# A change to a kernel

A Trainium2 kernel in raw Bass. Each change is traced through the code before it is run; then its result is given, and at the end why.

## The inputs

From the reference program:

~~~python
kernel_name = 'mk_seq_postln_d1_jaxref_r8_e3c83c'
~~~

The reference program's inputs, by name, type and shape:

~~~text
L0_attn_hidden_states: float32 [8, 512, 256]
L0_attn_W_qkvz: float32 [256, 12288]
L0_attn_W_ba: float32 [256, 64]
L0_attn_conv_weight: float32 [8192, 4]
L0_attn_A_log: float32 [32]
L0_attn_dt_bias: float32 [32]
L0_attn_norm_weight: float32 [128]
L0_attn_W_out: float32 [4096, 256]
L0_ffn_W_up: float32 [1024, 256]
L0_ffn_W_gate: float32 [1024, 256]
L0_ffn_W_down: float32 [256, 1024]
~~~

## The kernel

This version passes the check below. Parts that the changes do not touch are left out, as marked.

~~~python
import numpy as np
import concourse.bass as bass
from concourse import mybir
from contextlib import ExitStack
B, S, H = 8, 512, 256
NK, R, D = 16, 2, 128
NV = NK * R
KT = H // 128
C = 128
NC = S // C
NB = B * NC
NU = NC * R
TAPS = 4
WCOL = 2 * D + 2 * R * D
ITS = NK * B
LEVELS = 6
E = 1024
# ... lines 18 to 24 left out
ds = bass.ds
class Signal:
    def __init__(self, nc, ctx, name, per=1):
        self.sem, self.per = ctx.enter_context(nc.semaphore(name)), per
    def at(self, it, n):
        return it * self.per + n
    def wait(self, engine, it, n):
        if isinstance(it, int) and it < 0:
            return
        engine.wait_ge(self.sem, self.at(it, n))
def build(nc, io):
    with ExitStack() as ctx:
        def sb(name, shape, dt=f32):
            return ctx.enter_context(nc.sbuf_tensor(name, shape, dt))
# ... lines 39 to 42 left out
        with ExitStack() as attention:
            def sa(name, shape, dt=f32):
                return attention.enter_context(nc.sbuf_tensor(name, shape, dt))
# ... lines 46 to 48 left out
            m["rows_dram"] = nc.dram_tensor("rows_scratch", (ITS, 2, 3, R, S), bf16, kind="Internal").ap()
# ... lines 50 to 52 left out
def gates(nc, io, m):
    yacc, ident, wout, vec, cw, rows_dram = (m[k] for k in ("yacc", "ident", "wout", "vec", "cw", "rows_dram"))
    with ExitStack() as ctx:
        def sb(name, shape, dt=f32):
            return ctx.enter_context(nc.sbuf_tensor(name, shape, dt))
        def signal(name, per=1):
            return Signal(nc, ctx, name, per)
        wba = sb("wba", [128, KT, 2 * NV])
        xb = [sb(f"gxb{p}", [128, KT, S]) for p in range(2)]
# ... lines 62 to 79 left out
        parts = sb("parts", [128, NB, 2, 3, NV], bf16)
# ... lines 81 to 85 left out
        x_in = [signal(f"g_x_in{p}", 16) for p in range(2)]
# ... lines 87 to 89 left out
        turn_mm, turn_out, chain = signal("g_turn_mm"), signal("g_turn_out"), signal("g_chain")
# ... lines 91 to 115 left out
        def _(sp):
            for dst, src in loads[:FIRST]:
                sp.dma_start(dst, src).then_inc(consts_in.sem, 16)
            def load(b, p):
                ba_mm.wait(sp, b - 1, 0)
                sp.dma_start(xb[p][:, :, :], io["xT"][ds(b, 1), :, :, :].rearrange("a k p n -> p (a k) n")).then_inc(x_in[p].sem, 16)
# ... lines 122 to 126 left out
            for dst, src in loads[FIRST:]:
                sp.dma_start(dst, src).then_inc(more_in.sem, 16)
            rows_to_dram(sp, 0)
            for w in range(2):
                sp.wait_ge(rows_out[w].sem, 3 * B * 16)
            sp.wait_ge(more_in.sem, 16 * (len(loads) - FIRST))
        @block.tensor
        def _(pe):
            pe.wait_ge(consts_in.sem, LOADED)
            def project(b, p):
                pe.wait_ge(x_in[p].sem, x_in[p].at(b // 2, 16))
# ... lines 138 to 155 left out
            for g in range(NTURN):
# ... lines 157 to 163 left out
                last.then_inc(turn_mm.sem, 1)
        @block.scalar
        def _(act):
# ... lines 167 to 172 left out
            for g in range(NTURN):
                w, n0 = g // (NTURN // 2), g % (NTURN // 2) * 4
                act.wait_ge(turn_mm.sem, g + 1)
# ... lines 176 to 187 left out
        def _(ve):
# ... lines 189 to 196 left out
            def take(b):
                ve.wait_ge(ba_mm.sem, ba_mm.at(b, 1))
                nc.vector.tensor_copy(ba[:, ds(b * NC, NC), :, :].rearrange("p n a h -> p (n a h)"),
                                      pz[:, 0:NC * 2 * NV]).then_inc(ba_out.sem, 1)
            take(0)
            with ve.Fori(1, B) as b:
                take(b)
            ve.wait_ge(ba_out.sem, B)
# ... lines 205 to 232 left out
            link(nc.vector.scalar_tensor_tensor(out=hj[:, :, :], in0=sp_[:, :, 0, :], scalar=-1.0, in1=gs[:, :, :],
                                                op0=ALU.mult, op1=ALU.subtract))
            nc.vector.tensor_tensor(dl[:, :, :], hj[:, :, :], gl[:, :, :], ALU.add).then_inc(dl_ready.sem, 1)
            for w, src in enumerate((hj, gs)):
                link(nc.vector.tensor_copy(parts[:, :, w, 0, :], src[:, :, :]))
                link(nc.vector.tensor_tensor(r1[:, :, :], src[:, :, :], parts[:, :, w, 0, :], ALU.subtract))
                link(nc.vector.tensor_copy(parts[:, :, w, 1, :], r1[:, :, :]))
                link(nc.vector.tensor_tensor(r1[:, :, :], r1[:, :, :], parts[:, :, w, 1, :], ALU.subtract))
                nc.vector.tensor_copy(parts[:, :, w, 2, :], r1[:, :, :]).then_inc(parts_ready.sem, 1)
# ... lines 242 to 245 left out
def delta_rule(nc, io, m):
    yacc, ident, wout, vec, cw, rows_dram = (m[k] for k in ("yacc", "ident", "wout", "vec", "cw", "rows_dram"))
    with ExitStack() as ctx:
        def sb(name, shape, dt=f32):
            return ctx.enter_context(nc.sbuf_tensor(name, shape, dt))
        def signal(name, per=1):
            return Signal(nc, ctx, name, per)
        ident16 = sb("ident16", [128, 128], f16)
        identb = sb("identb", [128, 128], bf16)
        ident_esc = sb("ident_esc", [128, 128])
        neg = sb("neg", [128, 4, 128], bf16)
# ... lines 257 to 270 stand in the diff
        tokn = [sb(f"tokn{c}", [128, NC, D]) for c in range(2)]
        kq = [sb(f"kq{p}", [128, NC, 2, C]) for p in range(2)]
        vt = [sb(f"vt{p}", [128, NC, R, D]) for p in range(2)]
        zs = [sb(f"zs{p}", [128, NC, R, D]) for p in range(2)]
        kw = [sb(f"kw{p}", [128, NC, R, D]) for p in range(2)]
# ... lines 276 to 284 left out
        attn = [sb(f"attn{p}", [128, NU, C]) for p in range(2)]
        st = sb("st", [128, R, D])
        res = sb("res", [128, R, D])
        yb = sb("yb", [128, R, D])
        qe = sb("qe", [128, R, D])
        xo = sb("xo", [128, NC, R, D])
        rs = sb("rs", [128, NU])
        rse = sb("rse", [128, NU])
        rr = sb("rr", [128, NU])
# ... lines 294 to 299 stand in the diff
            return 6 * (c // 2) + 5 + c % 2
        def four(bank):
            return bank[:, :].rearrange("p (n c) -> p n c", n=4)
        def group(t, g):
            return t[:, 4 * g:4 * g + 4, :]
# ... lines 305 to 312 stand in the diff
        gram_mm, decay_mm, decay_ready, attn_ready, sys_ready, sys_diag, sys_rounded = (
            signal(n, 2) for n in ("gram_mm", "decay_mm", "decay_ready", "attn_ready", "sys_ready", "sys_diag", "sys_rounded"))
        u_first, t_first_mm, p_mm, p_ready, t_mm, u_mm = signal("u_first", 2), signal("t_first_mm", 2), signal("p_mm", 12), signal("p_ready", 12), signal("t_mm", 12), signal("u_mm", 12)
        u_ready = [signal(f"u_ready{g}", LEVELS) for g in range(2)]
        t_ready = [signal(f"t_ready{g}", LEVELS + 1) for g in range(2)]
        low_ready, resid_mm, resid_ready, fix_mm, inv_ready = (signal(n, 2) for n in ("low_ready", "resid_mm", "resid_ready", "fix_mm", "inv_ready"))
        ks_mm, qs_mm, res_ready, y_mm, y_ready, upd_mm, intra_mm, qe_ready, st_ready, o_ready = (
            signal(*a) for a in (("ks_mm", 3), ("qs_mm", 3), ("res_ready", 4), ("y_mm", 4), ("y_ready", 4), ("upd_mm", 3),
                                 ("intra_mm", 4), ("qe_ready", 3), ("st_ready", 3), ("o_ready", 4)))
        gated, o_squares, o_eps, o_rnorm, o_normed, o_turn_mm, xt_ready, out_mm, added = (
            signal(n, 2) for n in ("gated", "o_squares", "o_eps", "o_rnorm", "o_normed", "o_turn_mm", "xt_ready", "out_mm", "added"))
# ... lines 324 to 330 stand in the diff
            sp.dma_start(masks[:, :, :], io["masks"]).then_inc(consts_in.sem, 16)
# ... lines 332 to 346 stand in the diff
            with sp.Fori(1, ITS // 2) as j:
                load(2 * j, 0)
                load(2 * j + 1, 1)
        def late(*names):
            return [("late", *name) for name in names]
        def early(*names):
            return [("early", *name) for name in names]
        def back(*names):
            return [("back", *name) for name in names]
        g0, g1 = 0, 1
        K, Q, V0, V1 = range(4)
        def level(l, *between):
            chain = l < NC
            return (late(("p_mm", l)) + (back(("qs_mm", l)) if l and chain else []) + (back(("y", l), ("y_copy", l)) if chain else [])
                    + (back(("q_part", l)) if l and chain else []) + late(("p", l), ("ut_mm", 2 * l)) + (back(("update_mm", l)) if l < NC - 1 else [])
                    + late(("ut_mm", 2 * l + 1)) + (back(("intra_mm", l)) if chain else []) + sum(between, []) + late(("ut", l))
# ... lines 363 to 369 stand in the diff
            + back(("o_turn", g0), ("x_copy", g0)) + late(("p_mm", 5)) + early(("project", Q)) + late(("p", 5), ("ut_mm", 10), ("ut_mm", 11))
            + early(("tap", Q), ("conv", 0)) + late(("ut", 5)) + back(("o_square", g1), ("o_rnorm", g1)) + early(("conv", 1), ("project", V0))
            + late(("resid_mm", g0), ("resid_mm", g1), ("resid", g0), ("resid", g1)) + back(("out_mm", g0)) + early(("conv", 2), ("tap", V0)) + back(("o_norm", g1), ("added", g0))
            + early(("silu", K), ("silu", Q)) + late(("fix_mm", g0), ("fix_mm", g1), ("fix", g0), ("fix", g1)) + early(("project", V1))
            + early(("tap", V1), ("turn", K), ("turn", Q), ("squares", K), ("squares", Q), ("conv", 3), ("project_z", g0), ("project_z", g1))
            + early(("rnorm", K), ("rnorm", Q), ("conv", 4), ("normed", K), ("normed", Q), ("conv", 5)) + back(("o_turn", g1))
            + early(("z", g0), ("z", g1), ("back", K), ("kq", K), ("back", Q), ("kq", Q), ("kw", 0)) + back(("x_copy", g1))
            + early(("gram", g0), ("gram", g1)) + early(("silu", V0), ("silu", V1), ("system", g0), ("diagonal", g0), ("system", g1), ("diagonal", g1))
            + early(("turn", V0), ("turn", V1), ("rounded", g0), ("rounded", g1), ("vt", 0), ("vt", 1), ("attn", g0), ("u_first", g0), ("u_first", g1), ("attn", g1))
            + back(("out_mm", g1)) + early(("t_first", g0), ("t_first", g1)) + back(("added", g1))
        )
        LAST = ITS - 1
        def steps(engine, **parts):
            def step(s, p, streams=("late", "early", "back")):
                at = {"late": (s, p), "early": (s + 1, 1 - p), "back": (s - 1, 1 - p)}
                for stream, stage, n in ORDER:
                    if stream in streams and stage in parts:
                        parts[stage](*at[stream], n)
            step(-1, 1, ("early",))
            step(0, 0, ("late", "early"))
            step(1, 1)
            with engine.Fori(1, ITS // 2 - 1) as j:
                step(2 * j, 0)
                step(2 * j + 1, 1)
            step(LAST - 1, 0)
            step(LAST, 1, ("late", "back"))
            step(LAST + 1, 0, ("back",))
        proj_bank = (pb[0], pb[1], pb[2], pa[0], pa[2], pa[1])
        turn_bank = (pb[0], pb[1], pa[3], pb[2])
        def more(b):
            return not (isinstance(b, int) and b == LAST)
# ... lines 401 to 410 stand in the diff
                if c == V0:
# ... lines 412 to 428 stand in the diff
                if c == V0:
                    inv_ready.wait(pe, a - 1, 2)
                for n in range(NC):
                    last = nc.tensor.transpose(turn_bank[c][:, n * C:(n + 1) * C], conv[c][:, n * C:(n + 1) * C], ident[:, :])
                last.then_inc(turn_mm.sem, 1)
            def back_turn(a, p, c):
                pe.wait_ge(normed.sem, normed.at(a, c + 1))
                for n in range(NC):
                    last = nc.tensor.transpose(turn_bank[c][:, n * C:(n + 1) * C], tokn[c][:, n, :], ident[:, :])
                last.then_inc(back_mm.sem, 1)
            def gram(a, p, g):
# ... lines 440 to 443 left out
                    pe.wait_ge(z_ready.sem, z_ready.at(a, 2))
                for n in range(2):
                    nn = 2 * g + n
                    last = nc.tensor.matmul(pa[g][:, n * 2 * C:(n + 1) * 2 * C], kq[p][:, nn, 0, :],
                                            kq[p][:, nn, :, :], start=True, stop=True)
# ... lines 449 to 455 stand in the diff
                nc.tensor.matmul(pb[3][:, :], identb[:, :], neg[:, :, :].rearrange("p u c -> p (u c)"),
                                 start=True, stop=True)
# ... lines 458 to 465 stand in the diff
                pe.wait_ge(u_first.sem, u_first.at(a, g + 1))
                if g == 0:
                    pe.wait_ge(attn_ready.sem, attn_ready.at(a, 1))
                else:
# ... lines 470 to 498 left out
            def resid_product(a, p, g):
# ... lines 500 to 502 left out
                for u in range(4):
                    for part in range(2):
                        last = nc.tensor.matmul(pa[2 * g][:, u * C:(u + 1) * C], (a16, a_low)[part][:, 4 * g + u, :],
                                                t16_[:, 4 * g + u, :], start=(part == 0), stop=(part == 1))
# ... lines 507 to 513 left out
            def keys_state(b, p, n):
                pe.wait_ge(st_ready.sem, st_ready.at(b, n))
                pe.wait_ge(y_ready.sem, y_ready.at(b, n))
                nc.tensor.matmul(pb[0][:, 0:R * D], kq[p][:, n, 0, :], st[:, :, :], start=True, stop=True)\
                    .then_inc(ks_mm.sem, 1)
            def queries_state(b, p, n):
                pe.wait_ge(st_ready.sem, st_ready.at(b, n))
                pe.wait_ge(o_ready.sem, o_ready.at(b, n))
                nc.tensor.matmul(pb[1][:, 0:R * D], kq[p][:, n, 1, :], st[:, :, :], start=True, stop=True)\
                    .then_inc(qs_mm.sem, 1)
            def y(b, p, n):
# ... lines 525 to 529 left out
                for h in range(R):
                    last = nc.tensor.matmul(pb[0][:, h * D:(h + 1) * D], u32[p][:, unit(n, h), :], res[:, h, :],
                                            start=True, stop=True)
                last.then_inc(y_mm.sem, 1)
            def update_product(b, p, n):
                pe.wait_ge(y_ready.sem, y_ready.at(b, n + 1))
                if n == 0:
                    pe.wait_ge(kw_ready.sem, kw_ready.at(b, 2))
# ... lines 538 to 541 left out
                for h in range(R):
                    last = nc.tensor.matmul(pb[2][:, h * D:(h + 1) * D], kw[p][:, n, h, :], yb[:, h, :],
                                            start=True, stop=True)
                last.then_inc(upd_mm.sem, 1)
            def intra_product(b, p, n):
# ... lines 547 to 553 left out
                for h in range(R):
                    last = nc.tensor.matmul(pb[1][:, h * D:(h + 1) * D], attn[p][:, unit(n, h), :], yb[:, h, :],
                                            start=True, stop=True)
                last.then_inc(intra_mm.sem, 1)
            def o_turn(b, p, g):
# ... lines 559 to 565 left out
                for u in range(4):
                    last = nc.tensor.transpose(pb[3][:, u * C:(u + 1) * C], xo[:, 2 * g + u // R, u % R, :], ident[:, :])
                last.then_inc(o_turn_mm.sem, 1)
            def out_product(b, p, g):
                pe.wait_ge(xt_ready.sem, xt_ready.at(b, g + 1))
                for i in range(2):
                    for h in range(R):
                        last = nc.tensor.matmul(pb[3][:, i * H:(i + 1) * H], xt[:, unit(2 * g + i, h), :],
                                                wout[:, ds((b // B) * R + h, 1), :].rearrange("p a n -> p (a n)"),
                                                start=(h == 0), stop=(h == R - 1))
                last.then_inc(out_mm.sem, 1)
            steps(pe, project=project, project_z=project_z, turn=turn, back=back_turn, gram=gram, decay_mm=decay_product,
                  t_first=t_first, p_mm=p_product, ut_mm=ut_product, resid_mm=resid_product, fix_mm=fix_product,
                  ks_mm=keys_state, qs_mm=queries_state, y=y, update_mm=update_product, intra_mm=intra_product, o_turn=o_turn,
                  out_mm=out_product)
        @block.scalar
        def _(act):
            act.wait_ge(made.sem, made.at(0, MADE))
            def tap(a, p, c):
                if c == K:
                    act.wait_ge(small_ready.sem, small_ready.at(a, 1))
                act.wait_ge(proj_mm.sem, proj_mm.at(a, c + 1))
                turn_mm.wait(act, a - 1, c + 1)
                nc.scalar.activation(conv[c][:, :], proj_bank[c][:, :], ACT.Copy,
                                     scale=cws[p][:, c * TAPS + 3:c * TAPS + 4]).then_inc(tap_first.sem, 1)
            def silu(a, p, c):
                act.wait_ge(tapped.sem, tapped.at(a, convolved(c)))
                nc.scalar.activation(conv[c][:, :], conv[c][:, :], ACT.Silu).then_inc(silued.sem, 1)
            def z(a, p, g):
                act.wait_ge(proj_mm.sem, proj_mm.at(a, 5 + g))
                gated.wait(act, a - 2, 2)
# ... lines 597 to 605 stand in the diff
                act.wait_ge(turn_mm.sem, turn_mm.at(a, h + 3))
                res_ready.wait(act, a - 2, NC)
                nc.scalar.activation(vt[p][:, :, h, :], four(turn_bank[V0 + h]), ACT.Copy).then_inc(vt_ready.sem, 1)
            def keys_queries(a, p, c):
                act.wait_ge(back_mm.sem, back_mm.at(a, c + 1))
                qs_mm.wait(act, a - 2, 3)
                nc.scalar.activation(kq[p][:, :, c, :], four(turn_bank[c]), ACT.Copy).then_inc(kq_ready.sem, 1)
            def decay(a, p, g):
                act.wait_ge(decay_mm.sem, decay_mm.at(a, g + 1))
                attn_ready.wait(act, a - 1, 2)
                nc.scalar.activation(group(et, g), four(pb[3]), ACT.Exp).then_inc(decay_ready.sem, 1)
# ... lines 617 to 619 left out
            def t_first(a, p, g):
# ... lines 621 to 632 left out
            def y_copy(b, p, n):
# ... lines 634 to 638 left out
                nc.scalar.activation(yb[:, :, :], pb[0][:, 0:R * D].rearrange("p (h d) -> p h d", h=R), ACT.Copy)\
                    .then_inc(y_ready.sem, 1)
            def q_part(b, p, n):
                act.wait_ge(qs_mm.sem, qs_mm.at(b, n))
                act.wait_ge(o_ready.sem, o_ready.at(b, n))
                for h in range(R):
                    last = nc.scalar.activation(qe[:, h, :], pb[1][:, h * D:(h + 1) * D], ACT.Copy,
# ... lines 646 to 654 stand in the diff
                act.wait_ge(o_turn_mm.sem, o_turn_mm.at(b, g + 1))
                nc.scalar.activation(group(xt, g), four(pb[3]), ACT.Copy).then_inc(xt_ready.sem, 1)
            steps(act, tap=tap, silu=silu, z=z, squares=norm_squares, vt=values, kq=keys_queries, decay=decay,
# ... lines 658 to 666 stand in the diff
            ve.wait_ge(consts_in.sem, consts_in.at(0, 16 * NCONST))
# ... lines 668 to 673 stand in the diff
                    if back == 1:
                        ve.wait_ge(tap_first.sem, tap_first.at(a, c + 1))
                    else:
                        ve.wait_ge(tapped.sem, tapped.at(a, 6 * part + 2 * (back - 2) + (c % 2) + 1))
                    nc.vector.scalar_tensor_tensor(
                        out=conv[c][:, back:S], in0=proj_bank[c][:, 0:S - back],
                        scalar=cws[p][:, c * TAPS + 3 - back:c * TAPS + 4 - back], in1=conv[c][:, back:S],
                        op0=ALU.mult, op1=ALU.add).then_inc(tapped.sem, 1)
            def norm(a, p, c):
                ve.wait_ge(rnorm.sem, rnorm.at(a, c + 1))
                if c == K:
                    kw_ready.wait(ve, a - 1, 2)
                nc.vector.tensor_tensor(tokn[c][:, :, :], four(turn_bank[c]),
                                        rn[:, c, :, None].broadcast_to([128, NC, C]), ALU.mult).then_inc(normed.sem, 1)
            def by_decay(out, g, which):
                grams = pa[g][:, :].rearrange("p (n w c) -> p n w c", n=2, w=2)
                return nc.vector.tensor_tensor(group(out, g).rearrange("p (n h) c -> p n h c", h=R), per_head(grams[:, :, which, :]),
                                               group(et, g).rearrange("p (n h) c -> p n h c", h=R), ALU.mult)
            def system(a, p, g):
# ... lines 693 to 695 left out
            def attention(a, p, g):
                intra_mm.wait(ve, a - 2, NC)
                by_decay(attn[p], g, 1).then_inc(attn_ready.sem, 1)
            def first(a, p, g):
                ve.wait_ge(sys_rounded.sem, sys_rounded.at(a, g + 1))
                nc.vector.tensor_tensor(group(u16_, g), group(a16, g),
                                        mask2[:, None, :].broadcast_to([128, 4, C]), ALU.mult).then_inc(u_first.sem, 1)
            def t_first(a, p, g):
# ... lines 704 to 707 left out
            def factor(a, p, l):
# ... lines 709 to 726 left out
            def residual(b, p, n):
# ... lines 728 to 733 left out
                for h in range(R):
                    last = nc.vector.scalar_tensor_tensor(out=res[:, h, :], in0=pb[0][:, h * D:(h + 1) * D],
                                                          scalar=small[p][:, n, 0, h:h + 1], in1=vt[p][:, n, h, :],
                                                          op0=ALU.mult, op1=ALU.subtract)
# ... lines 738 to 741 left out
            def state(b, p, n):
                ve.wait_ge(upd_mm.sem, upd_mm.at(b, n + 1))
                if n == 0:
                    nc.vector.tensor_copy(st[:, :, :].rearrange("p h d -> p (h d)"), pb[2][:, 0:R * D]).then_inc(st_ready.sem, 1)
                else:
                    ve.wait_ge(st_ready.sem, st_ready.at(b, n))
                    for h in range(R):
                        last = nc.vector.scalar_tensor_tensor(out=st[:, h, :], in0=st[:, h, :],
                                                              scalar=small[p][:, n, 2, h:h + 1],
                                                              in1=pb[2][:, h * D:(h + 1) * D],
                                                              op0=ALU.mult, op1=ALU.add)
                    last.then_inc(st_ready.sem, 1)
            def output(b, p, n):
                ve.wait_ge(intra_mm.sem, intra_mm.at(b, n + 1))
                if n == 0:
                    o_turn_mm.wait(ve, b - 1, 2)
                    nc.vector.tensor_copy(xo[:, 0, :, :].rearrange("p h d -> p (h d)"), pb[1][:, 0:R * D]).then_inc(o_ready.sem, 1)
                else:
                    ve.wait_ge(qe_ready.sem, qe_ready.at(b, n))
                    nc.vector.tensor_tensor(xo[:, n, :, :], qe[:, :, :], pb[1][:, 0:R * D].rearrange("p (h d) -> p h d", h=R),
                                            ALU.add).then_inc(o_ready.sem, 1)
            def o_norm(b, p, g):
                ve.wait_ge(o_rnorm.sem, o_rnorm.at(b, g + 1))
                x = xo[:, 2 * g:2 * g + 2, :, :].rearrange("p n h d -> p (n h) d")
                nc.vector.tensor_tensor(x, x, rr[:, 4 * g:4 * g + 4, None].broadcast_to([128, 4, D]), ALU.mult)\
                    .then_inc(o_normed.sem, 1)
            def add(b, p, g):
                ve.wait_ge(out_mm.sem, out_mm.at(b, g + 1))
                y = yacc[:, ds((b % B) * NC + 2 * g, 2), :]
# ... lines 771 to 777 stand in the diff
            pool.wait_ge(made.sem, made.at(0, 1))
            for q in range(LEVELS):
                nc.gpsimd.tensor_copy(pl[q][:, :, :], ident[:, None, :].broadcast_to([128, NU, C])).then_inc(preset.sem, 1)
            def factors(a, p, _):
                qe_ready.wait(pool, a - 2, 3)
# ... lines 783 to 785 left out
                nc.gpsimd.tensor_copy(cws[p][:, :], cw[:, ds(a // B, 1), :].rearrange("p a n -> p (a n)"))
                nc.gpsimd.tensor_copy(small[p][:, :, :, :].rearrange("p n q h -> p (n q h)"),
                                      vec[:, ds(a, 1), :].rearrange("p a n -> p (a n)")).then_inc(small_ready.sem, 1)
            def rnorms(a, p, c):
# ... lines 790 to 793 left out
                nc.gpsimd.tensor_tensor(rn[:, c, :], ssqe[:, c, :], expo_eps[:, 0, :], ALU.pow).then_inc(rnorm.sem, 1)
            def weighted_keys(a, p, _):
                pool.wait_ge(normed.sem, normed.at(a, 1))
                upd_mm.wait(pool, a - 2, 3)
                pool.wait_ge(small_ready.sem, small_ready.at(a, 1))
                for h in range(R):
                    nc.gpsimd.tensor_tensor(kw[p][:, :, h, :], tokn[K][:, :, :],
                                            small[p][:, :, 1, h:h + 1].broadcast_to([128, NC, D]), ALU.mult)\
                        .then_inc(kw_ready.sem, 1)
            def diagonal(a, p, g):
                pool.wait_ge(sys_ready.sem, sys_ready.at(a, g + 1))
                pool.sem_inc(passed[1].sem, 1)
                nc.gpsimd.affine_select(out=group(a32, g), in_=group(a32, g), compare_op=ALU.not_equal, fill=1.0,
                                        base=0, pattern=[[0, 4], [-1, C]], channel_multiplier=1).then_inc(sys_diag.sem, 1)
            def low_part(a, p, g):
# ... lines 809 to 814 stand in the diff
                pool.wait_ge(o_ready.sem, o_ready.at(b, 2 * g + 2))
                nc.gpsimd.tensor_tensor(x, x, zs[p][:, 2 * g:2 * g + 2, :, :], ALU.mult).then_inc(gated.sem, 1)
            def o_rnorms(b, p, g):
                pool.wait_ge(o_squares.sem, o_squares.at(b, g + 1))
                nc.gpsimd.tensor_tensor(rse[:, 4 * g:4 * g + 4], rs[:, 4 * g:4 * g + 4], expo_eps[:, 3, :], ALU.add)\
                    .then_inc(o_eps.sem, 1)
# ... lines 821 to 827 stand in the diff
        def sb(name, shape, dt=f32):
            return ctx.enter_context(nc.sbuf_tensor(name, shape, dt))
        def signal(name, per=1):
            return Signal(nc, ctx, "f_" + name, per)
        def pair(name, per=1):
            return [signal(f"{name}{w}", per) for w in range(2)]
        wraw = sb("wraw", [128, 3, KT * E])
        wug = sb("wug", [128, 2, KT, E], f32r)
        wdn = sb("wdn", [128, ET, H], f32r)
        low = sb("low", [128, KT * E], bf16)
# ... lines 838 to 849 left out
        junk = sb("fjunk", [128, 2 * NC, H], bf16)
        centre = [sb(f"fcentre{w}", [128, NC, H]) for w in range(2)]
        xn = [sb(f"fxn{p}", [128, NC, H]) for p in range(2)]
        xnT = [sb(f"fxnT{p}", [128, 2, KT, S], f32r) for p in range(2)]
        hid = [sb(f"fhid{p}", [128, 2, ET, NC, C], f32r) for p in range(2)]
        up = [sb(f"fup{i}", [128, S]) for i in range(2)]
        prod = [sb(f"fprod{i}", [128, S]) for i in range(2)]
        ob = [sb(f"fob{p}", [128, NC, H]) for p in range(2)]
        yo = sb("fyo", [128, NC, H])
        pw = ctx.enter_context(nc.psum_tensor("pw", [128, 512], f32))
# ... lines 860 to 863 left out
        w_in, made, sums, total_mm, chain, tern = (signal(n) for n in ("w_in", "made", "sums", "total_mm", "chain", "tern"))
        meaned, means, centred, vars_ready, eps_in, rstd_ready, normed = (
            pair(n) for n in ("meaned", "means", "centred", "vars", "eps", "rstd", "normed"))
        turn_mm, turned, turned_low, up_mm, gate_mm, silued, prod_ready, hid_high, hid_low, down_mm, y_ready = (
            signal(*a) for a in (("turn_mm", 2), ("turned", 2), ("turned_low", 2), ("up_mm", ET), ("gate_mm", ET), ("silued", ET),
# ... lines 869 to 872 left out
        LAST = B - 1
# ... lines 874 to 879 left out
        beside = (
# ... lines 881 to 883 left out
            post(("down", 3), ("y", 1)) + pre(("norm", 0)) + post(("mean", 1)),
            post(("squares", 1), ("rstd", 1)),
            pre(("turn", 0), ("turned", 0), ("turned_low", 0)) + post(("norm", 1), ("store", 0)),
# ... lines 887 to 890 left out
        for t in range(ET):
            ORDER += mid(("up", t), ("gate", t), ("silu", t), ("prod", t)) + (mid(("high", t - 1), ("low", t - 1)) if t else []) + list(beside[t])
        ORDER += mid(("high", ET - 1), ("low", ET - 1))
        def steps(engine, **parts):
            def step(s, p, streams=("pre", "mid", "post")):
                at = {"mid": (s, p), "pre": (s + 1, 1 - p), "post": (s - 1, 1 - p)}
                for stream, stage, n in ORDER:
                    if stream in streams and stage in parts:
                        parts[stage](*at[stream], n)
            step(-1, 1, ("pre",))
            step(0, 0, ("pre", "mid"))
            step(1, 1)
            step(2, 0)
            with engine.Fori(2, B // 2) as j:
                step(2 * j - 1, 1)
                step(2 * j, 0)
            step(LAST, 1, ("mid", "post"))
            step(LAST + 1, 0, ("post",))
# ... lines 909 to 914 left out
        def _(sp):
            sp.dma_start(wraw[:, 0, :].rearrange("p (k n) -> p k n", k=KT), io["WupT"].rearrange("(k p) n -> p k n", p=128)).then_inc(w_in.sem, 16)
            sp.dma_start(wraw[:, 1, :].rearrange("p (k n) -> p k n", k=KT), io["WgateT"].rearrange("(k p) n -> p k n", p=128)).then_inc(w_in.sem, 16)
            sp.dma_start(wraw[:, 2, :].rearrange("p (k n) -> p k n", k=ET), io["WdownT"].rearrange("(k p) n -> p k n", p=128)).then_inc(w_in.sem, 16)
            sp.dma_start(expo_eps[:, :, :], io["expo_eps"]).then_inc(w_in.sem, 16)
            def store(i, p, _):
                sp.wait_ge(normed[1].sem, normed[1].at(i, 1))
# ... lines 922 to 924 left out
            for p in range(2):
                stored[p].wait(sp, B // 2 - 1, 16)
        @block.tensor
        def _(pe):
            pe.wait_ge(made.sem, made.at(0, 1))
            pe.wait_ge(sums.sem, sums.at(0, 3))
            nc.tensor.matmul(pw[:, 0:3], ones[:, :], asum[:, :], start=True, stop=True).then_inc(total_mm.sem, 1)
            def turn(i, p, k):
                if k == 0:
                    pe.wait_ge(normed[0].sem, normed[0].at(i, 1))
                    turned_low.wait(pe, i - 1, KT)
# ... lines 936 to 939 left out
                last.then_inc(turn_mm.sem, 1)
# ... lines 941 to 946 left out
            def up_product(i, p, t):
                if t == 0:
                    pe.wait_ge(tern.sem, tern.at(0, NTERN))
                    pe.wait_ge(turned_low.sem, turned_low.at(i, KT))
# ... lines 951 to 967 left out
        def _(act):
# ... lines 969 to 974 left out
            def turned_high(i, p, k):
                act.wait_ge(turn_mm.sem, turn_mm.at(i, k + 1))
# ... lines 977 to 992 left out
        def _(pool):
            pool.wait_ge(w_in.sem, w_in.at(0, 64))
# ... lines 995 to 999 left out
            def low_part(i, p, t):
                pool.wait_ge(hid_high.sem, hid_high.at(i, t + 1))
                down_mm.wait(pool, i - 2, NC)
                nc.gpsimd.tensor_tensor(hid[p][:, 1, t, :, :].rearrange("p n c -> p (n c)"), prod[t % 2][:, :],
                                        hid[p][:, 0, t, :, :].rearrange("p n c -> p (n c)"), ALU.subtract).then_inc(hid_low.sem, 1)
            steps(pool, rstd=deviation, low=low_part)
        @block.vector
        def _(ve):
# ... lines 1008 to 1012 left out
            nc.vector.memset(ones[:, :], 1.0).then_inc(made.sem, 1)
            def mean_out(i, p, w):
# ... lines 1015 to 1021 left out
                normed[w].wait(ve, i - 1, 1)
                nc.vector.tensor_tensor(centre[w][:, :, :], src, meanm[:, w, :, None].broadcast_to([128, NC, H]), ALU.subtract)\
                    .then_inc(centred[w].sem, 1)
            def norm(i, p, w):
                ve.wait_ge(rstd_ready[w].sem, rstd_ready[w].at(i, 1))
                if w == 0:
                    turn_mm.wait(ve, i - 2, KT)
# ... lines 1029 to 1031 left out
                nc.vector.tensor_tensor((xn if w == 0 else ob)[p][:, :, :], centre[w][:, :, :],
                                        rstd[:, w, :, None].broadcast_to([128, NC, H]), ALU.mult).then_inc(normed[w].sem, 1)
            def turned_low_part(i, p, k):
                ve.wait_ge(turned.sem, turned.at(i, k + 1))
                nc.vector.tensor_tensor(xnT[p][:, 1, k, :], pt[:, :], xnT[p][:, 0, k, :], ALU.subtract).then_inc(turned_low.sem, 1)
# ... lines 1037 to 1041 left out
            def y(i, p, g):
                ve.wait_ge(down_mm.sem, down_mm.at(i, 2 * g + 2))
                centred[1].wait(ve, i - 1, 1)
                ve.wait_ge(normed[0].sem, normed[0].at(i, 1))
# ... lines 1046 to 1048 left out
            ve.wait_ge(w_in.sem, w_in.at(0, 64))
# ... lines 1050 to 1057 left out
            for q in range(3):
                out = wug[:, q, :, :].rearrange("p k n -> p (k n)") if q < 2 else wdn[:, :, :].rearrange("p t h -> p (t h)")
                link(nc.vector.tensor_scalar(low[:, :], wraw[:, q, :], mhalfs[:, q:q + 1], None, ALU.is_lt))
                nc.vector.scalar_tensor_tensor(out=out, in0=wraw[:, q, :], scalar=half[:, q:q + 1], in1=low[:, :], op0=ALU.is_gt,
                                               op1=ALU.subtract).then_inc(tern.sem, 1)
# ... lines 1063 to 1081 left out
def kernel(L0_attn_hidden_states, L0_attn_W_qkvz, L0_attn_W_ba, L0_attn_conv_weight, L0_attn_A_log, L0_attn_dt_bias,
# ... lines 1083 to 1102 left out
    io = {n[3:]: nc.dram_tensor(n, a.shape, mybir.dt.from_np(a.dtype), kind="ExternalInput").ap() for n, a in arrays.items()}
    io["out"] = nc.dram_tensor("out", (B * S, H), f32, kind="ExternalOutput").ap()
# ... lines 1105 to 1107 left out
~~~

## The check

Each version is built for the chip and then run in the instruction-level simulator with its race detector on. The run must end, and the outputs must be finite and agree with the reference within bounds. A version can fail by a data race, a semaphore race, a deadlock, NaN or inf, wrong values, a read of memory that it has not written, or a refusal by the build. The simulator fills memory that was never written with NaN and refuses most reads of bytes that still belong to an earlier tile.

## Change 1, to the kernel above

~~~diff
--- before.py
+++ after.py
@@ -257,14 +257,13 @@
         masks = sb("masks", [128, LEVELS, 128], u16)
         mask2 = sb("mask2", [128, 128], f16)
         expo_eps = sb("expo_eps", [128, 5, NC])
-        wb = sb("wb", [128, KT, WCOL])
-        xb = sb("xb", [128, KT, S])
+        wb = sb("wb", [128, 2, KT * WCOL], f32r)
+        xb = sb("xb", [128, 2, KT * S], f32r)
         small = [sb(f"small{p}", [128, NC, KINDS, R]) for p in range(2)]
         cws = [sb(f"cws{p}", [128, 4 * TAPS]) for p in range(2)]
-        lrow = [sb(f"lrow{p}", [6, R, NC, C], bf16) for p in range(2)]
-        rrow = [sb(f"rrow{p}", [6, R, NC, C], bf16) for p in range(2)]
+        lrow = sb("lrow", [6, R, NC, C], bf16)
+        rrow = sb("rrow", [6, R, NC, C], bf16)
         conv = [sb(f"conv{c}", [128, S]) for c in range(4)]
-        junk = sb("junk", [128, 4 * NC, C], bf16)
         ssq = sb("ssq", [128, 2, NC])
         ssqe = sb("ssqe", [128, 2, NC])
         rn = sb("rn", [128, 2, NC])
@@ -294,6 +293,12 @@
         xt = sb("xt", [128, NU, C])
         pa = [ctx.enter_context(nc.psum_tensor(f"pa{i}", [128, 512], f32)) for i in range(4)]
         pb = [ctx.enter_context(nc.psum_tensor(f"pb{i}", [128, 512], f32)) for i in range(4)]
+        def pieces(which):
+            if which == 0:
+                return [(conv[2 + k][:, :], [xb[:, q, k * S:(k + 1) * S] for q in range(2)]) for k in range(KT)]
+            w = [wb[:, q, :].rearrange("p (k n) -> p k n", k=KT) for q in range(2)]
+            return ([(tokn[k][:, :, :].rearrange("p n c -> p (n c)"), [w[q][:, k, 0:S] for q in range(2)]) for k in range(KT)]
+                    + [(conv[0][:, :].rearrange("p (k n) -> p k n", k=KT), [w[q][:, :, S:WCOL] for q in range(2)])])
         def unit(n, h):
             return n * R + h
         def convolved(c):
@@ -305,8 +310,8 @@
         def per_head(x):
             return x[:, :, None, :].broadcast_to([128, 2, R, C])
         consts_in, made, preset = signal("consts_in", 16), signal("made"), signal("preset")
-        w_in, x_in, small_ready = signal("w_in", 16), signal("x_in", 16), signal("small_ready")
-        rows_in = [signal(f"rows_in{p}", 32) for p in range(2)]
+        w_in, x_in, small_ready = signal("w_in", 16 * (KT + 1)), signal("x_in", 16 * KT), signal("small_ready")
+        rows_in, split_high, split_low = signal("rows_in", 32), signal("split_high", 5), signal("split_low", 5)
         proj_mm, tap_first, tapped, silued, z_ready = signal("proj_mm", 6), signal("tap_first", 4), signal("tapped", 12), signal("silued", 4), signal("z_ready", 2)
         turn_mm, squares, eps_in, rnorm, normed = signal("turn_mm", 4), signal("squares", 2), signal("eps_in", 2), signal("rnorm", 2), signal("normed", 2)
         back_mm, kq_ready, vt_ready, kw_ready = signal("back_mm", 2), signal("kq_ready", 2), signal("vt_ready", 2), signal("kw_ready", 2)
@@ -324,7 +329,7 @@
         passed = [signal(f"passed{i}") for i in range(2)]
         block = ctx.enter_context(nc.Block())
         NCONST = 4
-        MADE = 6
+        MADE = 5
         @block.sync
         def _(sp):
             sp.dma_start(et[:, 0, :], io["neg"]).then_inc(consts_in.sem, 16)
@@ -332,15 +337,22 @@
             sp.dma_start(mask2[:, :], io["mask2"]).then_inc(consts_in.sem, 16)
             sp.dma_start(expo_eps[:, :, :], io["expo_eps"]).then_inc(consts_in.sem, 16)
             def load(a, p):
-                proj_mm.wait(sp, a - 1, 6)
-                sp.dma_start(wb[:, :, :], io["Wqkvz"].rearrange("(k p) (h n) -> h p k n", p=128, h=NK)[ds(a // B, 1)]
-                             .rearrange("a p k n -> p (a k) n")).then_inc(w_in.sem, 16)
-                sp.dma_start(xb[:, :, :], io["xT"][ds(a % B, 1)].rearrange("a k p n -> p (a k) n")).then_inc(x_in.sem, 16)
-                decay_mm.wait(sp, a - 2, 2)
-                sp.dma_start(lrow[p][3:6], rows_dram[ds(a, 1), 0].rearrange("a q h s -> (a q) h s")
-                             .rearrange("q h (n c) -> q h n c", n=NC)).then_inc(rows_in[p].sem, 16)
-                sp.dma_start(rrow[p][0:3], rows_dram[ds(a, 1), 1].rearrange("a q h s -> (a q) h s")
-                             .rearrange("q h (n c) -> q h n c", n=NC)).then_inc(rows_in[p].sem, 16)
+                w = io["Wqkvz"].rearrange("(k p) (h n) -> h p k n", p=128, h=NK)[ds(a // B, 1)]
+                back_mm.wait(sp, a - 1, 2)
+                kw_ready.wait(sp, a - 1, 2)
+                for k in range(KT):
+                    sp.dma_start(tokn[k][:, :, :].rearrange("p n c -> p (n c)"),
+                                 w[:, :, k, 0:S].rearrange("a p n -> p (a n)")).then_inc(w_in.sem, 16)
+                turn_mm.wait(sp, a - 1, 4)
+                sp.dma_start(conv[0][:, :].rearrange("p (k n) -> p k n", k=KT),
+                             w[:, :, :, S:WCOL].rearrange("a p k n -> p (a k) n")).then_inc(w_in.sem, 16)
+                for k in range(KT):
+                    sp.dma_start(conv[2 + k][:, :], io["xT"][ds(a % B, 1), k].rearrange("a p n -> p (a n)")).then_inc(x_in.sem, 16)
+                decay_mm.wait(sp, a - 1, 2)
+                sp.dma_start(lrow[3:6], rows_dram[ds(a, 1), 0].rearrange("a q h s -> (a q) h s")
+                             .rearrange("q h (n c) -> q h n c", n=NC)).then_inc(rows_in.sem, 16)
+                sp.dma_start(rrow[0:3], rows_dram[ds(a, 1), 1].rearrange("a q h s -> (a q) h s")
+                             .rearrange("q h (n c) -> q h n c", n=NC)).then_inc(rows_in.sem, 16)
             sp.wait_ge(made.sem, made.at(0, MADE))
             load(0, 0)
             load(1, 1)
@@ -363,7 +375,7 @@
                     + (back(("state", l), ("ks_mm", l + 1)) if l < NC - 1 else []) + (back(("out", l)) if chain else [])
                     + (back(("residual", l + 1)) if l < NC - 1 else []))
         ORDER = (
-            late(("low", g0), ("low", g1)) + level(0, early(("decay_mm", g0))) + early(("decay", g0)) + level(1, early(("decay_mm", g1))) + back(("gate", g0))
+            late(("low", g0), ("low", g1)) + level(0, early(("decay_mm", g0))) + early(("decay", g0), ("split", 0)) + level(1, early(("decay_mm", g1))) + back(("gate", g0)) + early(("split", 1))
             + early(("decay", g1)) + level(2) + back(("o_square", g0), ("o_rnorm", g0))
             + level(3) + back(("gate", g1), ("o_norm", g0)) + early(("small", 0)) + late(("p_mm", 4))
             + early(("project", K)) + late(("p", 4), ("ut_mm", 8), ("ut_mm", 9)) + early(("tap", K)) + late(("ut", 4))
@@ -401,10 +413,10 @@
         @block.tensor
         def _(pe):
             pe.wait_ge(made.sem, made.at(0, MADE))
+            PASSES = [(k, pw, px) for k in range(KT) for pw, px in ((0, 0), (0, 1), (1, 0))]
             def project(a, p, c):
                 if c == K:
-                    pe.wait_ge(w_in.sem, w_in.at(a, 16))
-                    pe.wait_ge(x_in.sem, x_in.at(a, 16))
+                    pe.wait_ge(split_low.sem, split_low.at(a, 5))
                     y_ready.wait(pe, a - 2, NC)
                 if c == Q:
                     o_ready.wait(pe, a - 2, NC)
@@ -412,17 +424,18 @@
                     st_ready.wait(pe, a - 2, NC - 1)
                 if c == V1:
                     resid_ready.wait(pe, a - 1, 1)
-                for k in range(KT):
-                    last = nc.tensor.matmul(proj_bank[c][:, :], wb[:, k, c * D:(c + 1) * D], xb[:, k, :],
-                                            start=(k == 0), stop=(k == KT - 1))
+                for i, (k, pw, px) in enumerate(PASSES):
+                    last = nc.tensor.matmul(proj_bank[c][:, :], wb[:, pw, k * WCOL + c * D:k * WCOL + (c + 1) * D],
+                                            xb[:, px, k * S:(k + 1) * S], start=(i == 0), stop=(i == len(PASSES) - 1))
                 last.then_inc(proj_mm.sem, 1)
             def project_z(a, p, g):
                 (resid_ready if g == 0 else inv_ready).wait(pe, a - 1, 2 if g == 0 else 1)
                 for n in range(2):
-                    for k in range(KT):
-                        last = nc.tensor.matmul(proj_bank[4 + g][:, n * R * D:(n + 1) * R * D],
-                                                xb[:, k, (2 * g + n) * C:(2 * g + n + 1) * C],
-                                                wb[:, k, 4 * D:4 * D + R * D], start=(k == 0), stop=(k == KT - 1))
+                    for i, (k, pw, px) in enumerate(PASSES):
+                        at = k * S + (2 * g + n) * C
+                        last = nc.tensor.matmul(proj_bank[4 + g][:, n * R * D:(n + 1) * R * D], xb[:, px, at:at + C],
+                                                wb[:, pw, k * WCOL + 4 * D:(k + 1) * WCOL],
+                                                start=(i == 0), stop=(i == len(PASSES) - 1))
                 last.then_inc(proj_mm.sem, 1)
             def turn(a, p, c):
                 pe.wait_ge(silued.sem, silued.at(a, c + 1))
@@ -449,7 +462,7 @@
                 last.then_inc(gram_mm.sem, 1)
             def decay_product(a, p, g):
                 if g == 0:
-                    rows_in[p].wait(pe, a // 2, 32)
+                    pe.wait_ge(rows_in.sem, rows_in.at(a, 32))
                     added.wait(pe, a - 3, 2)
                 else:
                     pe.wait_ge(decay_ready.sem, decay_ready.at(a, 1))
@@ -458,8 +471,8 @@
                 for n in range(2):
                     for h in range(R):
                         u = n * R + h
-                        last = nc.tensor.matmul(pb[3][:, u * C:(u + 1) * C], lrow[p][:, h, 2 * g + n, :],
-                                                rrow[p][:, h, 2 * g + n, :], start=False, stop=True,
+                        last = nc.tensor.matmul(pb[3][:, u * C:(u + 1) * C], lrow[:, h, 2 * g + n, :],
+                                                rrow[:, h, 2 * g + n, :], start=False, stop=True,
                                                 skip_group_check=True)
                 last.then_inc(decay_mm.sem, 1)
             def t_first(a, p, g):
@@ -597,9 +610,12 @@
                 nc.scalar.activation(zs[p][:, 2 * g:2 * g + 2, :, :].rearrange("p n h c -> p (n h c)"),
                                      proj_bank[4 + g][:, :], ACT.Silu).then_inc(z_ready.sem, 1)
             def norm_squares(a, p, c):
+                if c == K:
+                    kw_ready.wait(act, a - 1, 2)
+                back_mm.wait(act, a - 1, c + 1)
                 act.wait_ge(turn_mm.sem, turn_mm.at(a, c + 1))
                 for n in range(NC):
-                    last = nc.scalar.activation(junk[:, c * NC + n, :], turn_bank[c][:, n * C:(n + 1) * C], ACT.Square,
+                    last = nc.scalar.activation(tokn[c][:, n, :], turn_bank[c][:, n * C:(n + 1) * C], ACT.Square,
                                                 scale=1.0 if c == K else float(D) ** 0.5, accum_out=ssq[:, c, n:n + 1])
                 last.then_inc(squares.sem, 1)
             def values(a, p, h):
@@ -646,9 +662,10 @@
                                                 scale=small[p][:, n, 0, h:h + 1])
                 last.then_inc(qe_ready.sem, 1)
             def o_square(b, p, g):
+                out_mm.wait(act, b - 1, g + 1)
                 act.wait_ge(gated.sem, gated.at(b, g + 1))
                 for u in range(4):
-                    last = nc.scalar.activation(junk[:, 2 * NC + 4 * g + u, :], xo[:, 2 * g + u // R, u % R, :], ACT.Square,
+                    last = nc.scalar.activation(xt[:, 4 * g + u, :], xo[:, 2 * g + u // R, u % R, :], ACT.Square,
                                                 scale=float(D) ** -0.5, accum_out=rs[:, 4 * g + u:4 * g + u + 1])
                 last.then_inc(o_squares.sem, 1)
             def x_copy(b, p, g):
@@ -658,9 +675,8 @@
                   rounded=rounded, t_first=t_first, ut=ut, y_copy=y_copy, q_part=q_part, o_square=o_square, x_copy=x_copy)
         @block.vector
         def _(ve):
-            for q in range(2):
-                nc.vector.memset(lrow[q][:, :, :, :], 1.0)
-                nc.vector.memset(rrow[q][:, :, :, :], 1.0).then_inc(made.sem, 1)
+            nc.vector.memset(lrow[:, :, :, :], 1.0)
+            nc.vector.memset(rrow[:, :, :, :], 1.0).then_inc(made.sem, 1)
             nc.vector.tensor_copy(ident16[:, :], ident[:, :]).then_inc(made.sem, 1)
             nc.vector.tensor_copy(identb[:, :], ident[:, :]).then_inc(made.sem, 1)
             nc.vector.tensor_scalar(ident_esc[:, :], ident[:, :], ESC, None, ALU.mult).then_inc(made.sem, 1)
@@ -668,6 +684,12 @@
             nc.vector.tensor_copy(neg[:, :, :], et[:, 0:1, :].broadcast_to([128, 4, C])).then_inc(made.sem, 1)
             ve.wait_ge(made.sem, made.at(0, MADE))
             ve.wait_ge(preset.sem, preset.at(0, LEVELS))
+            def split_high_part(a, p, which):
+                proj_mm.wait(ve, a - 1, 6)
+                arrived = (x_in, w_in)[which]
+                ve.wait_ge(arrived.sem, arrived.at(a, arrived.per))
+                for raw, parts in pieces(which):
+                    nc.vector.tensor_copy(parts[0], raw).then_inc(split_high.sem, 1)
             def convolve(a, p, i):
                 part, back = i // 3, i % 3 + 1
                 for c in (2 * part, 2 * part + 1):
@@ -771,7 +793,7 @@
                 added.wait(ve, b - 1, 2)
                 nc.vector.tensor_tensor(y, y, pb[3][:, :].rearrange("p (n h) -> p n h", n=2), ALU.add)\
                     .then_inc(added.sem, 1)
-            steps(ve, conv=convolve, normed=norm, system=system, attn=attention, u_first=first, t_first=t_first, p=factor,
+            steps(ve, split=split_high_part, conv=convolve, normed=norm, system=system, attn=attention, u_first=first, t_first=t_first, p=factor,
                   ut=ut, resid=resid, fix=fix, residual=residual, y=y, state=state, out=output, o_norm=o_norm, added=add)
         @block.gpsimd
         def _(pool):
@@ -809,6 +831,10 @@
                 pool.wait_ge(sys_rounded.sem, sys_rounded.at(a, g + 1))
                 resid_mm.wait(pool, a - 1, 2)
                 nc.gpsimd.tensor_tensor(group(a_low, g), group(a32, g), group(a16, g), ALU.subtract).then_inc(low_ready.sem, 1)
+            def split_low_part(a, p, which):
+                for n, (raw, parts) in enumerate(pieces(which)):
+                    pool.wait_ge(split_high.sem, split_high.at(a, (KT if which else 0) + n + 1))
+                    nc.gpsimd.tensor_tensor(parts[1], raw, parts[0], ALU.subtract).then_inc(split_low.sem, 1)
             def gate(b, p, g):
                 x = xo[:, 2 * g:2 * g + 2, :, :]
                 pool.wait_ge(z_ready.sem, z_ready.at(b, g + 1))
@@ -821,7 +847,7 @@
                 pool.wait_ge(o_eps.sem, o_eps.at(b, g + 1))
                 nc.gpsimd.tensor_tensor(rr[:, 4 * g:4 * g + 4], rse[:, 4 * g:4 * g + 4], expo_eps[:, 0, :], ALU.pow)\
                     .then_inc(o_rnorm.sem, 1)
-            steps(pool, small=factors, rnorm=rnorms, kw=weighted_keys, diagonal=diagonal, low=low_part, gate=gate, o_rnorm=o_rnorms)
+            steps(pool, split=split_low_part, small=factors, rnorm=rnorms, kw=weighted_keys, diagonal=diagonal, low=low_part, gate=gate, o_rnorm=o_rnorms)
 def feed_forward(nc, io, m):
     yacc, ident = m["yacc"], m["ident"]
     with ExitStack() as ctx:
~~~

### Trace

1. Hunks in order.
   - Buffers: `wb` becomes `[128, 2, KT*WCOL]` f32r, `xb` becomes `[128, 2, KT*S]` f32r, `lrow`/`rrow` go from two copies to one, and `junk` goes.
   - `pieces(which)` maps staging buffers (`conv[2]`, `conv[3]`, `tokn[0]`, `tokn[1]`, `conv[0]`) to slices of `xb` and `wb`.
   - Signals: `w_in` per 48, `x_in` per 32, one `rows_in` per 32, new `split_high` and `split_low` per 5. MADE goes from 6 to 5.
   - `load` fills the staging buffers with new waits.
   - ORDER gains `split` 0 and 1.
   - `project` and `project_z` run six passes per product.
   - `decay_product` uses the single rows.
   - `norm_squares` writes its scratch to `tokn[c]`, and `o_square` writes its scratch to `xt`.
   - Vector has fewer memsets and adds `split_high_part`; gpsimd adds `split_low_part`.

2. Space per partition. `wb` goes from 6144 to 12288 bytes and `xb` from 4096 to 8192, which adds 10240. The rows drop two of four 2048-byte tensors, saving 4096, and `junk` saves 16*128*2 = 4096. Net growth is 2048 bytes. Lines 276-284 are left out, so no total can be formed. The printed semaphores of `delta_rule` number about 66, one more than before.

3. Shapes. WCOL = 256 + 512 = 768 and S = 512. The staged `w[:, :, k, 0:S]` is 512 columns, the size of `tokn[k]` (4*128). `S:WCOL` is 256 columns times KT = 512, the size of `conv[0]`. In `pieces`, `w[q][:, :, S:WCOL]` is [128, 2, 256] and matches the rearranged `conv[0]`. `project` reads `k*768 + c*128`, at most column 512 for c = 3, so it stays in the first part. `project_z` reads `k*768+512 : (k+1)*768`, which is 256 columns. The x slice `k*512 + (2g+n)*128` ends at 1024. All are in bounds, and every column of both halves is written: x by two pieces, w by 2*512 + 2*256 = 1536.

4. DMA views. `"a p n -> p (a n)"` merges a size-1 axis whose stride is not 512. The former load merged `(a k)` with equally unrelated strides, so a size-1 axis merges by its count. Every view has partitions in dim 0 on the SBUF side.

5. Operand legality. Both matmul operands are f32r, each output is at most 512 fp32 in one bank, and the stationary operand is 128 columns. `wb` and `xb` are written by `tensor_copy` on Vector and by a subtract on gpsimd, both in SBUF. `feed_forward` already writes `hid[p][:, 1, ...]` f32r from a gpsimd subtract with an f32r `in1`. The Trainium skill's PSUM page bars gpsimd from PSUM; `pieces` names only SBUF.

6. Numerics. high = rounded raw, low = raw - high. PASSES gives (0,0), (0,1), (1,0) for each k, missing only low*low, which is of second order in the rounding. `start=(i == 0)` clears the bank's bits. In `project_z` the second n's start clears bits of the first half only after that group's six matmuls are issued. The skill's PSUM page says only bits, not data, are cleared, so the first half stays.

7. MADE. Increments are `rrow` 1, `ident16` 1, `identb` 1, `ident_esc` 1, `neg` 1, total 5. The `lrow` memset has no increment; it precedes the `rrow` memset on Vector, whose queue the TensorE page calls strict FIFO, and MADE = 5 also needs four later Vector instructions. DMAs then fill `lrow[3:6]` and `rrow[0:3]`; the other halves keep 1.0.

8. Can a load overwrite staging still in use? `load(a)` waits `back_mm(a-1, 2)` and `kw_ready(a-1, 2)` before `tokn`. The readers of `tokn` are `back_turn` on PE and `weighted_keys`, whose two increments are both needed. The writers are `norm_squares` and `norm`, and `back_turn` waits `normed`, which follows `rnorm`. For `conv[0]`, `conv[2]`, `conv[3]`, `turn_mm(a-1, 4)` covers all four turns of PE, each after `silued`, hence after tap and convolution. The raw readers of stage a-1 precede `split_low(a-1, 5)`, which precedes `proj_mm(a-1)`, which precedes all turns. Closed.

9. Can tap overwrite `conv[0]` while gpsimd still reads raw w? `tap(a, K)` waits `proj_mm(a, 1)`; project K waits `split_low.at(a, 5)`, five gpsimd subtracts, each after its Vector copy. `tap(V0)` on `conv[2]` is later. `norm_squares` on `tokn[c]` waits `turn_mm(a, c+1)`, later still. Closed by `pe.wait_ge(split_low.sem, split_low.at(a, 5))`.

10. Can a split overwrite `xb`/`wb` during the previous projection? `split_high_part` waits `proj_mm(a-1, 6)`, project_z g1 included. Gpsimd writes half 1 only after `split_high(a, ...)`. Counts: which = 0 gives 1, 2; which = 1 waits 2+n+1 = 3, 4, 5. These match Vector's order.

11. Semaphore counts. a = 0: `x_in` 32, `w_in` 48. a = 1: 64 and 96. a = 127: 4096 and 6144. Each wait asks for the full total; the DMA page warns that a partial count says nothing when transfers share a semaphore. Stage a+1 increments start only after `back_mm(a, 2)` or `turn_mm(a, 4)`, which lie behind stage a's split waits. `rows_in`: PE waits a*32+32; the next rows DMA waits `decay_mm(a, 2)`, after that wait and after the reads. No later increment can fill an earlier wait.

12. Loops. Step -1 runs split for a = 0; negative waits return. Step 0 runs a = 1, step 1 a = 2, the loop middle (j = 30) a = 61 and 62, and step LAST-1 a = 127; the last two steps carry no early. SP loads 0, 1, then 2..127. Loads and splits both total 128.

13. Deadlock? In step s, stage a = s+1, PE first needs `rows_in(s+1)`. SP reaches it after `back_mm(s, 2)`, `kw_ready(s, 2)`, `turn_mm(s, 4)` and `decay_mm(s, 2)`, all issued in step s-1. Vector does level 0, split 0, level 1, split 1. Gpsimd does low, split 0, gate g0, split 1. Gate g0 needs `o_ready(b, 2)`, made in Vector's level 1, before split 1. Project K comes after level 3 on PE, and neither split waits for anything PE issues after it. At step 0, `load(1)` needs the stage-0 turns of step -1, which need only `load(0)`. No cycle.

14. `norm_squares` into `tokn[c]`: added waits `back_mm(a-1, c+1)` and `kw_ready(a-1, 2)` are met a step earlier. `norm` overwrites it after `rnorm`, which rests on `squares`; lines 790-793 hold the middle wait and are left out, but `ssqe` feeds the printed pow and is computed from `ssq` in the same chain as before.

15. `o_square` into `xt`: group g was last read by `out_product(b-1, g)`, units `2*(2g+i)+h` = 4g..4g+3. The new wait `out_mm(b-1, g+1)` covers it, issued at the end of the previous step at latest. `x_copy(b, g)` then overwrites on the same engine after `o_turn_mm`, behind `o_normed`. PE meanwhile may read group 0 for `out_mm(b, g0)` while g1 is scratch: disjoint. b = 0 gives -1, skipped.

16. Weighing. The riskiest new accesses are the staging writes into `tokn` and `conv`, closed by the `back_mm`, `kw_ready` and `turn_mm` waits in `load` and by `split_low(a, 5)` in `project`. Residual doubts are the space total that cannot be formed and the builder's handling of slices after a dynamic `ds`. The printed lines show no fault, so a pass is forecast.

Verdict before the run: it passes the check (chance of passing: 86 in 100).

### Result

The version passed the check.

## Why change 1 passed

A near version was refused by the build:

~~~text
ValueError: only gpsimd can initiate dmas that cast (dtypes that differ, or float32r to float32r), but attempted to cast in_=AP(tensor=DRamTensorHandle(name='in_Wqkvz', shape=VecI64([256, 12288]), dtype=dt.float32r, base_partition=0, manual_sbuf_range=None, manual_base_name=None, donated_from=None), offset=0, ap=[[12288, 128], [1572864, 2], [1, 768]], const_val=None, runtime_checks=(), dep_tracking_offset=None) to out=AP(tensor=SBTensorHandle(name='wb', shape=VecI64([128, 2, 1536]), dtype=dt.float32r, base_partition=0, manual_sbuf_range=None, manual_base_name=None, donated_from=None), offset=1536, ap=[[3072, 128], [768, 2], [1, 768]], const_val=None, runtime_checks=(), dep_tracking_offset=No [cut]
~~~

From that version to this one (the hunks that bear on the fault; one other is left out):

~~~diff
--- before.py
+++ after.py
@@ -294,4 +294,10 @@
         pa = [ctx.enter_context(nc.psum_tensor(f"pa{i}", [128, 512], f32)) for i in range(4)]
         pb = [ctx.enter_context(nc.psum_tensor(f"pb{i}", [128, 512], f32)) for i in range(4)]
+        def pieces(which):
+            if which == 0:
+                return [(conv[2 + k][:, :], [xb[:, q, k * S:(k + 1) * S] for q in range(2)]) for k in range(KT)]
+            w = [wb[:, q, :].rearrange("p (k n) -> p k n", k=KT) for q in range(2)]
+            return ([(tokn[k][:, :, :].rearrange("p n c -> p (n c)"), [w[q][:, k, 0:S] for q in range(2)]) for k in range(KT)]
+                    + [(conv[0][:, :].rearrange("p (k n) -> p k n", k=KT), [w[q][:, :, S:WCOL] for q in range(2)])])
         def unit(n, h):
             return n * R + h
@@ -332,8 +338,15 @@
             sp.dma_start(expo_eps[:, :, :], io["expo_eps"]).then_inc(consts_in.sem, 16)
             def load(a, p):
-                proj_mm.wait(sp, a - 1, 6)
-                sp.dma_start(wb[:, 1, :].rearrange("p (k n) -> p k n", k=KT), io["Wqkvz"].bitcast(f32r).rearrange("(k p) (h n) -> h p k n", p=128, h=NK)[ds(a // B, 1)]
-                             .rearrange("a p k n -> p (a k) n")).then_inc(w_in.sem, 16)
-                sp.dma_start(xb[:, 1, :].rearrange("p (k n) -> p k n", k=KT), io["xT"].bitcast(f32r)[ds(a % B, 1)].rearrange("a k p n -> p (a k) n")).then_inc(x_in.sem, 16)
+                w = io["Wqkvz"].rearrange("(k p) (h n) -> h p k n", p=128, h=NK)[ds(a // B, 1)]
+                back_mm.wait(sp, a - 1, 2)
+                kw_ready.wait(sp, a - 1, 2)
+                for k in range(KT):
+                    sp.dma_start(tokn[k][:, :, :].rearrange("p n c -> p (n c)"),
+                                 w[:, :, k, 0:S].rearrange("a p n -> p (a n)")).then_inc(w_in.sem, 16)
+                turn_mm.wait(sp, a - 1, 4)
+                sp.dma_start(conv[0][:, :].rearrange("p (k n) -> p k n", k=KT),
+                             w[:, :, :, S:WCOL].rearrange("a p k n -> p (a k) n")).then_inc(w_in.sem, 16)
+                for k in range(KT):
+                    sp.dma_start(conv[2 + k][:, :], io["xT"][ds(a % B, 1), k].rearrange("a p n -> p (a n)")).then_inc(x_in.sem, 16)
                 decay_mm.wait(sp, a - 1, 2)
                 sp.dma_start(lrow[3:6], rows_dram[ds(a, 1), 0].rearrange("a q h s -> (a q) h s")
@@ -404,5 +417,5 @@
             def project(a, p, c):
                 if c == K:
-                    pe.wait_ge(split_low.sem, split_low.at(a, 2))
+                    pe.wait_ge(split_low.sem, split_low.at(a, 5))
                     y_ready.wait(pe, a - 2, NC)
                 if c == Q:
@@ -672,9 +685,10 @@
             ve.wait_ge(made.sem, made.at(0, MADE))
             ve.wait_ge(preset.sem, preset.at(0, LEVELS))
-            def split_high_part(a, p, i):
+            def split_high_part(a, p, which):
                 proj_mm.wait(ve, a - 1, 6)
-                part, arrived = ((xb, x_in), (wb, w_in))[i]
-                ve.wait_ge(arrived.sem, arrived.at(a, 16))
-                nc.vector.tensor_copy(part[:, 0, :], part[:, 1, :].bitcast(f32)).then_inc(split_high.sem, 1)
+                arrived = (x_in, w_in)[which]
+                ve.wait_ge(arrived.sem, arrived.at(a, arrived.per))
+                for raw, parts in pieces(which):
+                    nc.vector.tensor_copy(parts[0], raw).then_inc(split_high.sem, 1)
             def convolve(a, p, i):
                 part, back = i // 3, i % 3 + 1
@@ -818,9 +832,8 @@
                 resid_mm.wait(pool, a - 1, 2)
                 nc.gpsimd.tensor_tensor(group(a_low, g), group(a32, g), group(a16, g), ALU.subtract).then_inc(low_ready.sem, 1)
-            def split_low_part(a, p, i):
-                pool.wait_ge(split_high.sem, split_high.at(a, i + 1))
-                part = (xb, wb)[i]
-                nc.gpsimd.tensor_tensor(part[:, 1, :], part[:, 1, :].bitcast(f32), part[:, 0, :], ALU.subtract)\
-                    .then_inc(split_low.sem, 1)
+            def split_low_part(a, p, which):
+                for n, (raw, parts) in enumerate(pieces(which)):
+                    pool.wait_ge(split_high.sem, split_high.at(a, (KT if which else 0) + n + 1))
+                    nc.gpsimd.tensor_tensor(parts[1], raw, parts[0], ALU.subtract).then_inc(split_low.sem, 1)
             def gate(b, p, g):
                 x = xo[:, 2 * g:2 * g + 2, :, :]
~~~

The easiest break was the load's dtype. `wb` and `xb` are now `f32r`, and the loads are issued by `sp.dma_start`. The rule comes from the near version's message, "only gpsimd can initiate dmas that cast (dtypes that differ, or float32r to float32r)", and the Trainium skill's DMA page agrees: casts are SWDGE only, and a float32r destination always casts.

The near version loaded `io["Wqkvz"].bitcast(f32r)` straight into `wb[:, 1, :]`. The message shows exactly that pair, both float32r, with offset 1536, which is the start of half 1. Its `xb` load has the same form, but the build stopped before naming it.

This version instead loads into `tokn[k]`, `conv[0]` and `conv[2 + k]`, which `sb` makes `f32` by default. Only `nc.vector.tensor_copy(parts[0], raw)` and the gpsimd subtract write `wb` and `xb`, and neither is a DMA.

Borrowing those buffers adds lifetimes, and the printed waits cover them. Before the load overwrites them come `back_mm.wait(sp, a - 1, 2)`, `kw_ready.wait(sp, a - 1, 2)` and `turn_mm.wait(sp, a - 1, 4)`. Before the kernel reuses them comes `pe.wait_ge(split_low.sem, split_low.at(a, 5))`, which counts 2 pieces of x and 3 of w.

The trace in hindsight. The forecast was right. Steps 8 to 11 decided it: the lifetimes of the borrowed buffers, the counts 2 + 3 = 5, and the DMA totals 32 and 48 per stage.

There is a gap: step 4 checked the shapes of the DMA views and step 5 the compute operands, but neither asked whether an SP DMA may touch an `f32r` tile, the rule that refused the near version.

Step 14 rested partly on left-out waits in `rnorms`, and step 15's order through `o_turn` does too. The pass settles, for the simulator, the space total and the slices after `ds` that step 16 left open, and those unseen waits. It settles nothing about the chip.

To carry over. When a tile that an SP DMA fills becomes float32r, check the dtype at both ends of that DMA. If the data is staged in borrowed f32 buffers instead, check the waits before the load and before the first reuse.
